# A change to a kernel

A Trainium2 kernel in Tile for eight cores. Each change is traced through the code before it is run; then its result is given, and at the end why.

## The reference

~~~python
import numpy as np
import jax
import jax.numpy as jnp
def _softmax(x, axis=-1):
    return jax.nn.softmax(x, axis=axis)
def _gelu(x):
    return jax.nn.gelu(x, approximate=True)
def _silu(x):
    return jax.nn.silu(x)
def _sigmoid(x):
    return jax.nn.sigmoid(x)
def _layernorm(x, axis=-1, eps=1e-05):
    m = jnp.mean(x, axis=axis, keepdims=True)
    v = jnp.var(x, axis=axis, keepdims=True)
    return (x - m) / jnp.sqrt(v + eps)
def _scatter_add(tgt, idx, src, axis=0):
    return tgt.at[idx].add(src)
def _segment_sum(src, seg, n):
    return jax.ops.segment_sum(src, seg, n)
kernel_name = 'mk_rec_standalone_d1_rec_r8_53cfa7'
def setup_float32(seed: int=0):
    np.random.seed(seed)
    _w = jnp.asarray
    def _rec_inputs():
        import jax
        import jax.numpy as jnp
        _rk = jax.random.key(0)
        r_x = -0.000392918 + 0.999932 * jax.random.normal(jax.random.fold_in(_rk, 1), (2048, 32, 64), jnp.float32)
        return r_x
    r_x = _rec_inputs()
    def _L0_rec_setup():
        import jax, jax.numpy as jnp
        import numpy as np
        BATCH = 1024
        NUM_FIELDS = 32
        EMBED_DIM = 64
        NUM_IX = NUM_FIELDS * (NUM_FIELDS - 1) // 2
        key = jax.random.key(0)
        kx, kk = jax.random.split(key)
        x = jax.random.normal(kx, (BATCH, NUM_FIELDS, EMBED_DIM), dtype=jnp.float32)
        fan = EMBED_DIM + EMBED_DIM
        limit = float(np.sqrt(6.0 / fan))
        kernel = jax.random.uniform(kk, (EMBED_DIM, NUM_IX, EMBED_DIM), dtype=jnp.float32, minval=-limit, maxval=limit)
        return {'x': x, 'kernel': kernel}
    _L0_rec_all = _L0_rec_setup()
    _L0_rec_in = {k: v for k, v in _L0_rec_all.items() if k in ('kernel',)}
    del _L0_rec_all
    return {'r_x': r_x, 'L0_rec_kernel': _L0_rec_in['kernel']}
def reference_float32(r_x, L0_rec_kernel):
    import jax
    import jax.numpy as jnp
    def _L0_rec_ref(x, kernel):
        import jax, jax.numpy as jnp
        import numpy as np
        BATCH = 1024
        NUM_FIELDS = 32
        EMBED_DIM = 64
        NUM_IX = NUM_FIELDS * (NUM_FIELDS - 1) // 2
        num_fields = x.shape[1]
        row, col = np.triu_indices(num_fields, k=1)
        p = x[:, row]
        q = x[:, col]
        out = jnp.einsum('bni,oni,bno->bn', p, kernel, q)
        return out
    y = _L0_rec_ref(r_x, L0_rec_kernel)
    return y
_drawn_inputs = setup_float32
def setup_float32(seed=0):
    import zlib
    import numpy as np
    out = dict(_drawn_inputs(seed))
    spreads = {}
    factors = {}
    for name, (base, spread) in spreads.items():
        noise = np.random.default_rng([zlib.crc32(name.encode()), seed]).standard_normal(out[name].shape)
        drawn = base * np.exp(spread * noise) if base else spread * noise
        out[name] = jnp.asarray(drawn.astype(out[name].dtype))
    for name, factor in factors.items():
        out[name] = (out[name] * factor).astype(out[name].dtype)
    return out
def setup_inputs():
    return {k: jnp.asarray(v).astype(jnp.bfloat16) for k, v in setup_float32(0).items()}
def reference(**inputs):
    out = reference_float32(**{k: v.astype(jnp.float32) for k, v in inputs.items()})
    return jax.tree.map(lambda v: v.astype(jnp.bfloat16), out)
~~~

## The kernel

This version passes the check below.

~~~python
import concourse.bass as bass
import concourse.tile as tile
from concourse import mybir
from concourse.masks import make_identity
from concourse.replica_groups import get_cc_xor_peer_info
F, E, B = 32, 64, 256
NIX = F * (F - 1) // 2
BF = mybir.dt.bfloat16
FP = mybir.dt.float32
MUL = mybir.AluOpType.mult
ET = mybir.EngineType
CHUNKS = [(13, 12, 14, 15, 9, 8, 7, 6), (3, 2, 1, 0), (5, 4), (11, 10)]
XP = ((0, 8), (8, 12), (12, 14), (14, 16))
HEAD = [[(13, 1), (13, 2)], [(12, 2), (12, 3)], [(12, 1), (14, 1)]]
def n0(r):
    return r * (F - 1) - r * (r - 1) // 2
def nof(r, c):
    return n0(r) + c - r - 1
def input_shard_spec():
    return {"r_x": (("core_a", "core_b", "hbm"), None, None)}
class Group:
    def __init__(self, ci):
        self.ci = ci
        self.cells = {}
        self.diag = False
def plan_chunk(ci, ks):
    ds = sorted({k // 2 for k in ks})
    last = ci == len(CHUNKS) - 1
    def group(tiles):
        g = Group(ci)
        for jj, (k, j) in enumerate(tiles):
            for h in range(2):
                g.cells[(h, jj)] = ("p", k, 2 * k + 2 * j + h)
        return g
    head = [[group(t)] for t in HEAD] if ci == 0 else []
    quads, lones, twos, ones = [], [], [], []
    for k in ks[4:] if ci == 0 else ks:
        t = [(k, j) for j in range(1, 16 - k)]
        if ci == 0:
            t.sort(reverse=True)
        while len(t) >= 4:
            quads.append([group(t[0:2]), group(t[2:4])])
            t = t[4:]
        if len(t) >= 2:
            twos.append(t[:2])
            t = t[2:]
        ones += t
        if len(twos) == 2:
            lo, hi = sorted(twos)
            twos = []
            quads.append([group([lo[0], hi[0]]), group([lo[1], hi[1]])])
    lones += [group(t) for t in twos]
    ones.sort(key=lambda t: ks.index(t[0]))
    lones += [group(sorted(ones[i:i + 2])) for i in range(0, len(ones), 2)]
    g = Group(ci)
    g.diag = True
    for i, d in enumerate(ds):
        g.cells[(i // 2, i % 2)] = ("d", d, None)
    lones.insert(0 if last else len(lones), g)
    items = head + quads + [[q] for q in lones]
    groups = [q for it in items for q in it]
    segs, w, col = [], 0, {}
    for d in ds:
        lo, hi = n0(4 * d), n0(4 * d + 4)
        if segs and segs[-1][1] == lo:
            segs[-1] = (segs[-1][0], hi, segs[-1][2])
        else:
            segs.append((lo, hi, w))
        for n in range(lo, hi):
            col[n] = w + n - lo
        w += hi - lo
    return groups, col, w, segs, items
UNITS = """
0 1 3 5 56 62 17 16 18 41+39 21 13 20 46 33 35+31 25+30 34 45 40+38 32 19+22 43 14+15 36 24 44 12+9 37 49 10
57 27+29 47 54+52 58 53+51 42 7+8 6 61 23 63 59+60 64 4 48+50 11 55 26+28 2
"""
ORDER = """
m0 c0 t12 m1 k12 t8 x0 k8 m2 c1 x1 M3 c2 m4 r1 x2 c4 x50 m8 c8 M5 m6 m7 p45 x3 r3 x45 t4 c6 m10 r2 x39 c7 c10
m11 k4 t0 m9 x38 c11 c9 m12 k0 M17 x47 m15 c12 r8 c15 r6 r7 m14 p27 x6 M16 c14 m19 x27 c19 p30 r9 r12 r4 x7
m23 c23 x23 M18 m13 c13 m24 r5 c24 p25 x8 r11 x41 r0 m22 M21 m30 c22 c30 r14 x11 p25 x10 m25 c25 M20 x21 m29
r23 r22 c29 m27 r21 p30 x12 r18 m28 c27 M33 r13 x16 c28 m34 c34 r25 p17 r10 x14 m26 r15 M45 m38 c26 c38 r16
r17 m37 r33 r19 m40 x32 p17 x18 c37 c40 x49 r45 M32 x28 m42 r26 r20 m39 r29 r34 c42 r27 m46 p37 x20 c39 M43 o0
x19 c46 m41 c41 r32 r30 m31 p9 x22 r40 c31 x13 r38 m35 x9 M36 r37 m48 p37 r41 c35 r39 m50 c48 r28 r46 c50 x24
M44 x15 m53 r43 r24 m56 c53 p46 x26 x46 m51 M49 c56 r42 c51 m55 p4 c55 r44 x29 r36 x36 m57 M47 r35 c57 r31 m54
p4 m52 r49 x33 r48 r50 x31 r47 M58 x48 o1 c54 m62 r51 r57 c52 c62 m59 x35 M61 r53 c59 m60 r58 x34 c60 x5 r52
r55 p43 r54 r56 o2 x40 m64 x43 c64 r62 m63 r61 c63 r59 x42 x44 r60 r63 r64 o3
"""
TR = {12: 2, 8: 4, 4: 4, 0: 4}
def schedule():
    units = [[int(g) for g in u.split("+")] for u in UNITS.split()]
    pooled, ops = {}, []
    for w in ORDER.split():
        op, a = w[0], int(w[1:])
        if op in "mM":
            ops.append(("mm1", a, op == "M"))
        elif op == "p":
            ops.append(("pool", a, pooled.get(a, 0)))
            pooled[a] = pooled.get(a, 0) + 1
        elif op == "x":
            ops.append(("mult", a, pooled.get(a, 0)))
        elif op == "o":
            ops += [("mine", a), ("send", a)]
        else:
            name = {"c": "copy", "r": "red", "t": "tr", "k": "xa"}[op]
            ops.append((name, a, TR[a]) if op in "tk" else (name, a))
    return ops, units
def kernel(tc, ins, outs):
    nc = tc.nc
    x, kern = ins["r_x"], ins["L0_rec_kernel"]
    out = outs[0]
    plans = [plan_chunk(ci, c) for ci, c in enumerate(CHUNKS)]
    xf = x[:, :, :].rearrange("(t p) f e -> t p (f e)", p=128)
    kap = kern[:, :, :]
    with tc.sbuf_pool(name="const", bufs=1) as cp, tc.sbuf_pool(name="st1", bufs=8) as st1, tc.sbuf_pool(name="st2", bufs=4) as st2, tc.sbuf_pool(name="pr1", bufs=16) as pr1, tc.sbuf_pool(name="pr2", bufs=8) as pr2, tc.psum_pool(name="sums", bufs=2) as accp, tc.psum_pool(name="mms", bufs=2) as mms, tc.psum_pool(name="mmd", bufs=1) as mmd:
        xa = cp.tile([128, 16, B], BF, name="xa")
        xd = cp.tile([128, 9, B], BF, name="xd")
        zero = cp.tile([128, 512], BF, name="zero")
        both = cp.tile([128, 2], BF, name="both")
        ident = cp.tile([128, 128], BF, name="ident")
        xn = [cp.tile([128, 2, (b - a) * 128], BF, name=f"xn{a}") for a, b in XP]
        make_identity(nc, ident[:])
        nc.vector.memset(zero[:, 0:128], 0.0)
        nc.vector.memset(zero[:, 128:512], 0.0)
        nc.vector.memset(both[:], 0.0)
        nc.vector.memset(both[0:64, 0:1], 1.0)
        nc.vector.memset(both[64:128, 1:2], 1.0)
        kts = {}
        def load_x(i, eng):
            a, b = XP[i]
            eng.dma_start(xn[i][:], xf[:, :, a * 128:b * 128].rearrange("t p f -> p t f"))
        def load_k(klo, khi, eng=nc.sync):
            nlo, nhi = n0(2 * klo), n0(2 * khi + 2)
            kt = cp.tile([128, nhi - nlo, E], BF, name=f"kt{klo}")
            for k in range(klo, khi + 1):
                kts[k] = (kt, nlo)
            src = bass.AP(kap.tensor, kap.offset + nlo * E, [[0, 2], [NIX * E, 64], [1, (nhi - nlo) * E]])
            eng.dma_start(kt[:].rearrange("p n e -> p (n e)"), src)
        def kw(r, c, h):
            kt, nlo = kts[r // 2]
            return kt[h * 64:h * 64 + 64, nof(r, c) - nlo, :]
        load_x(3, nc.sync)
        load_k(13, 15)
        load_x(2, nc.sync)
        load_k(12, 12)
        load_x(1, nc.sync)
        load_k(9, 9)
        load_k(8, 8)
        load_x(0, nc.sync)
        for k in (7, 6, 3):
            load_k(k, k)
        def load_xd(lo):
            a = lo * 8
            nc.sync.dma_start(xd[0:64, a // 2:a // 2 + 4, :], xa[0:64, a:a + 8:2, :])
            nc.sync.dma_start(xd[64:128, a // 2:a // 2 + 4, :], xa[0:64, a + 1:a + 8:2, :])
        mine = [cp.tile([128, 2, p[2]], BF, name=f"mine{ci}") for ci, p in enumerate(plans)]
        every = [cp.tile([128, 8, 2, p[2]], BF, name=f"every{ci}") for ci, p in enumerate(plans)]
        def transposes(k0, nk, pool, nm):
            tp = pool.tile([128, nk, B], BF, name=nm)
            i = [j for j, (a, b) in enumerate(XP) if a <= k0 < b][0]
            for k in range(nk):
                o = (k0 - XP[i][0] + k) * 128
                for t in range(2):
                    nc.tensor.transpose(tp[:, k, t * 128:t * 128 + 128], xn[i][:, t, o:o + 128], ident[:])
            return tp
        groups = [g for p in plans for g in p[0]]
        plan, units = schedule()
        where = {g: (u, i) for u, m in enumerate(units) for i, g in enumerate(m)}
        ng = len(groups)
        sums = {}
        prod, staged, src = {}, {}, {}
        def mm1(gi, direct):
            g = groups[gi]
            pool, nm = (mmd, "tpd") if direct else (mms, "tps")
            tp = pool.tile([128, 2, 2, B], FP, name=nm)
            src[gi] = tp
            for j in range(2):
                for p in range(2):
                    for h in range(2):
                        it = g.cells.get((h, j))
                        if it is None:
                            continue
                        dst = tp[p * 64:p * 64 + 64, h, j, :]
                        if it[0] == "p":
                            _, k, c = it
                            hs = h * 64
                            lhs = kw(2 * k + p, c, h)
                            rhs = xa[hs:hs + 64, c // 2, :]
                        else:
                            kk = 2 * it[1] + p
                            lhs = kw(2 * kk, 2 * kk + 1, 1)
                            rhs = xa[64:128, kk, :]
                        nc.tensor.matmul(dst, lhs, rhs, start=True, stop=True, skip_group_check=True)
        def partner(g):
            if g.diag:
                d = [it[1] for it in g.cells.values()]
                if len(d) == 4:
                    return xd[:, d[0]:d[0] + 6, :].rearrange("p (h j) b -> p h j b", j=3)[:, :, 0:2, :]
                return xd[:, d[0]:d[0] + len(d), :]
            ks = [g.cells[(0, j)][1] for j in range(len(g.cells) // 2)]
            if len(ks) == 1:
                return xa[:, ks[0]:ks[0] + 1, :].to_broadcast([128, 2, B])
            k0, k1 = ks
            ap = xa[:, k0:k0 + 1, :].to_broadcast([128, 2, B]) if k0 == k1 else xa[:, k0:k1 + 1:k1 - k0, :]
            return ap.unsqueeze(1).to_broadcast([128, 2, 2, B])
        def view(g, t, i=0):
            t = t[:, 2 * i:2 * i + 2]
            if g.diag and len(g.cells) < 4:
                return t.rearrange("p h j b -> p (h j) b")[:, 0:len(g.cells), :]
            if len(g.cells) == 2:
                return t[:, :, 0, :]
            return t
        def buf(d, u, pools, nm):
            if u not in d:
                n = len(units[u])
                d[u] = pools[n - 1].tile([128, 2 * n, 2, B], BF, name=f"{nm}{n}")
            return d[u]
        def stage(gi):
            u, i = where[gi]
            nc.scalar.copy(view(groups[gi], buf(staged, u, (st1, st2), "st"), i), view(groups[gi], src[gi]))
        def mult(u, lo, hi=None, eng=nc.vector):
            g = groups[units[u][0]]
            pr = buf(prod, u, (pr1, pr2), "pr")
            st = staged.get(u, src.get(units[u][0]))
            if g.diag or len(g.cells) < 4:
                return eng.tensor_tensor(view(g, pr), view(g, st), partner(g), op=MUL)
            hi = hi or 2 * len(units[u])
            x = partner(g)[:, 0:1]
            if hi - lo > 1:
                x = x.to_broadcast([128, hi - lo, 2, B])
            return eng.tensor_tensor(pr[:, lo:hi], st[:, lo:hi], x, op=MUL)
        def red(gi):
            g = groups[gi]
            ci = g.ci
            _, col, w, _, _ = plans[ci]
            if ci not in sums:
                sums[ci] = accp.tile([128, 2, 256], FP, name="sums")
                nc.tensor.matmul(sums[ci][:, :, 0:w], zero[:, 0:128], zero[:, 0:2 * w].rearrange("p (t n) -> p t n", t=2), start=True, stop=True, skip_group_check=True)
            u, i = where[gi]
            for (h, j), (kind, k, c) in sorted(g.cells.items()):
                r = (2 * k, 2 * k + 1) if kind == "p" else (4 * k, 4 * k + 2)
                a, b = (col[nof(q, c if kind == "p" else q + 1)] for q in r)
                for t in range(2):
                    nc.tensor.matmul(sums[ci][:, t, a:b + 1:b - a], prod[u][:, 2 * i + h, j, t * 128:t * 128 + 128], both[:], start=False, stop=True, skip_group_check=True)
        def send(cc, ci):
            for arm in tc.SwitchCoreId([ET.Pool, ET.SP], n=256):
                rank = arm.logical % 8
                infos = [get_cc_xor_peer_info(arm.logical % 128 ^ rank ^ r, r, node_id_4=arm.node_id_4) for r in range(1, 8)]
                if rank:
                    i = infos[rank - 1]
                    cc.remote_dma(every[ci][:, rank], mine[ci][:], remote_sem=cc.sems[ci], pid=i.peer_pid, routing_id=i.peer_routing_id, dma_engine_mask=i.peer_dma_mask)
                    continue
                for lo, hi, o in plans[ci][3]:
                    nc.sync.dma_start(out[:B, lo:hi].rearrange("(t p) n -> p t n", p=128), mine[ci][:, :, o:o + hi - lo])
                cc.wait_inc(cc.sems[ci], sum(bin(i.peer_dma_mask).count("1") for i in infos), acquire=[every[ci][:]])
                got = every[ci][:, 1:].rearrange("p r t n -> p (r t) n")
                for lo, hi, o in plans[ci][3]:
                    nc.sync.dma_start(out[B:, lo:hi].rearrange("(r p) n -> p r n", p=128), got[:, :, o:o + hi - lo])
        with tc.collective(replica_groups=[list(range(8))], shared_outs=[e[:] for e in every], sems=len(CHUNKS)) as cc:
            cc.wait_entry_barrier(synchronizes=[])
            with tc.manual_schedule(engines={ET.PE, ET.Activation, ET.DVE, ET.SP, ET.Pool}):
                warm = mmd.tile([128, 2, 512], FP, name="tpd")
                def dummies(n):
                    for i in range(n):
                        nc.tensor.matmul(warm[0:64, 0, 0:127], zero[:, 0:64], zero[:, 0:127], start=True, stop=True, skip_group_check=True)
                dummies(17)
                tt = transposes(14, 2, mms, "tps")
                dummies(5)
                nc.vector.tensor_copy(xa[:, 14:16, :], tt[:])
                pend, prev = {}, None
                for op, *a in plan:
                    if op == "mm1":
                        mm1(*a)
                    elif op == "copy":
                        stage(a[0])
                    elif op == "mult":
                        prev = mult(*a)
                    elif op == "pool":
                        ins = mult(a[0], a[1], a[1] + 1, nc.gpsimd)
                        if prev is not None:
                            tc.add_manual_dep(ins.ins, prev.ins.name, mybir.DependencyInfo(mybir.DependencyClass.Sync, mybir.DependencyReason.DATA), reason="shared SBUF port")
                    elif op == "send":
                        send(cc, a[0])
                    elif op == "red":
                        red(a[0])
                    elif op == "tr":
                        pend[("x", a[0])] = transposes(a[0], a[1], mmd, "tpd")
                    elif op == "xa":
                        nc.vector.tensor_copy(xa[:, a[0]:a[0] + a[1], :], pend[("x", a[0])][:])
                        if a[0] == 0:
                            load_xd(1)
                            load_xd(0)
                            for k in (2, 1, 0):
                                load_k(k, k)
                            load_k(4, 5)
                            load_k(10, 11)
                    elif op == "mine":
                        eng = nc.vector.tensor_copy if a[0] == len(CHUNKS) - 1 else nc.scalar.copy
                        eng(mine[a[0]][:], sums[a[0]][:, :, 0:plans[a[0]][2]])
~~~

## The check

Each version is built for the chip and then run in the instruction-level simulator with its race detector on. The run must end, and the outputs must be finite and agree with the reference within bounds. A version can fail by a data race, a semaphore race, a deadlock, NaN or inf, wrong values, a read of memory that it has not written, or a refusal by the build. The simulator fills memory that was never written with NaN and refuses most reads of bytes that still belong to an earlier tile. Tile gives a tile its slot at its first write; tiles of one tag take their slots in the order in which the code first writes them, while other ready work may be reordered; a deadlock over slots is found when the kernel is built.

## Change 1, to the kernel above

~~~diff
--- before.py
+++ after.py
@@ -71,19 +71,19 @@
         w += hi - lo
     return groups, col, w, segs, items
 UNITS = """
-0 1 3 5 56 62 17 16 18 41+39 21 13 20 46 33 35+31 25+30 34 45 40+38 32 19+22 43 14+15 36 24 44 12+9 37 49 10
-57 27+29 47 54+52 58 53+51 42 7+8 6 61 23 63 59+60 64 4 48+50 11 55 26+28 2
+0 1 3 7 56 62 15 13 18 39+38 22 17 27 46 30 34+35 32 24 45 33 37+41 21+19 43 14+16 42 23 44 10+11 29+25 54 9
+57 31+36 51 52+53 58 49+48 40 8 61 20 63 60+59 64 4 50+47 5+6 12 55 28+26 2
 """
 ORDER = """
-m0 c0 t12 m1 k12 t8 x0 k8 m2 c1 x1 M3 c2 m4 r1 x2 c4 x50 m8 c8 M5 m6 m7 p45 x3 r3 x45 t4 c6 m10 r2 x39 c7 c10
-m11 k4 t0 m9 x38 c11 c9 m12 k0 M17 x47 m15 c12 r8 c15 r6 r7 m14 p27 x6 M16 c14 m19 x27 c19 p30 r9 r12 r4 x7
-m23 c23 x23 M18 m13 c13 m24 r5 c24 p25 x8 r11 x41 r0 m22 M21 m30 c22 c30 r14 x11 p25 x10 m25 c25 M20 x21 m29
-r23 r22 c29 m27 r21 p30 x12 r18 m28 c27 M33 r13 x16 c28 m34 c34 r25 p17 r10 x14 m26 r15 M45 m38 c26 c38 r16
-r17 m37 r33 r19 m40 x32 p17 x18 c37 c40 x49 r45 M32 x28 m42 r26 r20 m39 r29 r34 c42 r27 m46 p37 x20 c39 M43 o0
-x19 c46 m41 c41 r32 r30 m31 p9 x22 r40 c31 x13 r38 m35 x9 M36 r37 m48 p37 r41 c35 r39 m50 c48 r28 r46 c50 x24
-M44 x15 m53 r43 r24 m56 c53 p46 x26 x46 m51 M49 c56 r42 c51 m55 p4 c55 r44 x29 r36 x36 m57 M47 r35 c57 r31 m54
-p4 m52 r49 x33 r48 r50 x31 r47 M58 x48 o1 c54 m62 r51 r57 c52 c62 m59 x35 M61 r53 c59 m60 r58 x34 c60 x5 r52
-r55 p43 r54 r56 o2 x40 m64 x43 c64 r62 m63 r61 c63 r59 x42 x44 r60 r63 r64 o3
+m0 t12 c0 m1 c1 k12 t8 x0 k8 m2 x1 c2 M3 x2 m4 c4 r0 m8 M7 m5 c8 x50 p38 x3 x38 m6 x44 r2 t4 k4 c5 m12 c6 m9
+c12 t0 m11 x46 c9 c11 k0 m10 M15 m14 c10 x47 c14 r3 r4 p27 r6 x6 m16 M13 m20 x27 c16 r10 c20 r12 r1 p30 m19 x7
+M18 c19 m17 m23 r7 x23 p30 x8 r15 x40 c17 m21 M22 c23 r9 m29 c21 r11 r16 m25 x11 p25 r13 c29 x10 x21 M27 c25
+p25 m28 x12 x28 c28 r18 m26 r20 r8 m31 c26 M30 c31 m32 r27 r5 r22 c32 p16 m36 c36 x14 M24 m37 x49 c37 r29 r19
+r14 m40 p16 x17 r30 r26 m45 M33 r32 c40 c45 x32 p37 m41 x19 r24 x18 r17 c41 m38 c38 r28 M43 m46 c46 o0 r31 m39
+m35 r33 r45 c39 x20 r23 c35 p9 x22 r21 m34 x13 M42 r41 x9 p37 c34 m50 c50 r43 r38 x24 x15 m47 r46 r36 c47 M44
+m49 c49 r39 p45 x26 r25 m56 c56 m48 M54 r34 r44 c48 x45 m55 c55 r40 r37 r42 p4 x29 r35 o1 m57 M51 m53 r50 x36
+p4 x33 r54 c57 c53 m52 r49 M58 x31 m62 c52 x48 r48 r57 x35 r56 m60 c62 c60 M61 m59 r55 r47 x34 r58 r52 r53 r51
+x5 m64 c59 m63 o2 r62 c64 p42 x39 r61 x42 r59 c63 x43 x41 r60 r64 r63 o3
 """
 TR = {12: 2, 8: 4, 4: 4, 0: 4}
 def schedule():
@@ -115,15 +115,21 @@
         xa = cp.tile([128, 16, B], BF, name="xa")
         xd = cp.tile([128, 9, B], BF, name="xd")
         zero = cp.tile([128, 512], BF, name="zero")
-        both = cp.tile([128, 2], BF, name="both")
+        pairs = cp.tile([128, 2], BF, name="pairs")
+        spread = {}
         ident = cp.tile([128, 128], BF, name="ident")
         xn = [cp.tile([128, 2, (b - a) * 128], BF, name=f"xn{a}") for a, b in XP]
         make_identity(nc, ident[:])
         nc.vector.memset(zero[:, 0:128], 0.0)
         nc.vector.memset(zero[:, 128:512], 0.0)
-        nc.vector.memset(both[:], 0.0)
-        nc.vector.memset(both[0:64, 0:1], 1.0)
-        nc.vector.memset(both[64:128, 1:2], 1.0)
+        nc.vector.memset(pairs[:], 0.0)
+        nc.vector.memset(pairs[0:64, 0:1], 1.0)
+        nc.vector.memset(pairs[64:128, 1:2], 1.0)
+        for k in (13, 12, 14, 15, 9, 8, 7, 6, 3, 2, 1, 0, 5, 4, 11, 10):
+            spread[k] = cp.tile([128, 63 - 2 * k], BF, name=f"spread{k}")
+            nc.gpsimd.memset(spread[k][:], 0.0)
+            nc.gpsimd.memset(spread[k][0:64, 0:1], 1.0)
+            nc.gpsimd.memset(spread[k][64:128, 62 - 2 * k:63 - 2 * k], 1.0)
         kts = {}
         def load_x(i, eng):
             a, b = XP[i]
@@ -166,7 +172,7 @@
         plan, units = schedule()
         where = {g: (u, i) for u, m in enumerate(units) for i, g in enumerate(m)}
         ng = len(groups)
-        sums = {}
+        sums, emitted = {}, {}
         prod, staged, src = {}, {}, {}
         def mm1(gi, direct):
             g = groups[gi]
@@ -234,13 +240,20 @@
             _, col, w, _, _ = plans[ci]
             if ci not in sums:
                 sums[ci] = accp.tile([128, 2, 256], FP, name="sums")
-                nc.tensor.matmul(sums[ci][:, :, 0:w], zero[:, 0:128], zero[:, 0:2 * w].rearrange("p (t n) -> p t n", t=2), start=True, stop=True, skip_group_check=True)
+                nc.tensor.matmul(sums[ci][:, :, 0:w], zero[:, 0:128], zero[:, 0:2 * w].rearrange("p (t n) -> p t n", t=2), start=True, stop=False, skip_group_check=True)
             u, i = where[gi]
-            for (h, j), (kind, k, c) in sorted(g.cells.items()):
-                r = (2 * k, 2 * k + 1) if kind == "p" else (4 * k, 4 * k + 2)
-                a, b = (col[nof(q, c if kind == "p" else q + 1)] for q in r)
+            emitted[ci] = emitted.get(ci, 0) + len(g.cells)
+            done = emitted[ci] == sum(len(q.cells) for q in groups if q.ci == ci)
+            for i2, ((h, j), (kind, k, c)) in enumerate(sorted(g.cells.items())):
+                fin = done and i2 == len(g.cells) - 1
                 for t in range(2):
-                    nc.tensor.matmul(sums[ci][:, t, a:b + 1:b - a], prod[u][:, 2 * i + h, j, t * 128:t * 128 + 128], both[:], start=False, stop=True, skip_group_check=True)
+                    wt = prod[u][:, 2 * i + h, j, t * 128:t * 128 + 128]
+                    if kind == "p":
+                        a = col[nof(2 * k, c)]
+                        nc.tensor.matmul(sums[ci][:, t, a:a + 63 - 2 * k], wt, spread[k][:], start=False, stop=fin, skip_group_check=True)
+                    else:
+                        a, b = col[n0(4 * k)], col[n0(4 * k + 2)]
+                        nc.tensor.matmul(sums[ci][:, t, a:b + 1:b - a], wt, pairs[:], start=False, stop=fin, skip_group_check=True)
         def send(cc, ci):
             for arm in tc.SwitchCoreId([ET.Pool, ET.SP], n=256):
                 rank = arm.logical % 8
~~~

### Trace

1. The diff, hunk by hunk.
 - `UNITS` and `ORDER`: regroup staged units and reorder all `m/M/c/x/p/r/t/k/o` operations. Tags touched: `tps`, `tpd`, `sums`, `st1`, `st2`, `pr1`, `pr2`.
 - Constants: `both` becomes `pairs`. Sixteen `spread{k}` tiles `[128, 63 - 2 * k]` are added, filled by `nc.gpsimd.memset`.
 - `emitted` counts cells per chunk.
 - `red`: the zeroing matmul gets `stop=False`. "p" cells write a contiguous run of `63 - 2 * k` columns using `spread[k]`; "d" cells keep the strided pair using `pairs`. `stop=fin` goes only on a chunk's last cell.

2. Group numbers under the new units.
 - Chunk 0: three head groups, quads k9 (3,4), k8 (5,6), mixed (7,8), k7 (9-12), k6 (13-16), lone 17, diagonal 18.
 - Chunk 1: k3 19-24, k2 25-30, k1 31-36, k0 37-42, mixed 43,44, lone 45, diagonal 46.
 - Chunk 2: k5 47-50, k4 51-54, mixed 55,56, lone 57, diagonal 58. Chunk 3: 59-62, diagonal 63, lone 64.
 - `mult` uses one partner for a joined unit, so its members must share it. 39+38 and 37+41 are k0; 34+35 and 31+36 are k1; 21+19 are k3; 29+25 and 28+26 are k2; 14+16 are k6; 10+11 are k7; 5+6 are k8; 52+53 are k4; 49+48 and 50+47 are k5; 60+59 are k11. Each pair agrees.

3. Does `ORDER` starve a PSUM slot?
 - `tpd` has one slot. M3 is unit 2, and `x2` precedes M7; M7 is unit 3, and `x3` precedes `t4`; `k4` precedes `t0`, and `k0` precedes M15. Then x6 precedes M13, x7 M18, x8 M22, x10 M27, x12 M30, x14 M24, x17 M33. Late: x33 precedes M58 and x35 precedes M61.
 - `tps` has two slots. First trips: `m8 ... m5 c8 ... m6` gives m6 the slot that c8 drains, and `c5 m12` does the same for m12.
 - `sums` has two slots. Reductions 0 to 18 all come before `o0`, with r17 among the last. Reductions 19 to 46 precede `o1`. Chunk 2's first reduction, r50, comes after both. All of 47 to 58 precede `o2`, and chunk 3's first, r62, follows `o2`. No cycle appears here.

4. Staging and products.
 - Could Pool touch PSUM? It must not. Its units 38, 27, 30, 25, 16, 37, 9, 45, 4 and 42 are groups 8, 10+11, 9, 23, 32, 40, 39+38, 50+47, 56 and 60+59. None is an `M`. Each has its needed `c` first: c8 before p38, c10 and c11 before p27, c32 before p16, c56 before p4, c60 before p42. The later `x42` follows c59.
 - `pr1` has 16 slots, and first writes through x11 number about 14, with reductions freeing several meanwhile. `st2` has 4; early units 46, 27, 23 and 21 are multiplied as later ones begin. No wait on a later instruction of the same queue was found.

5. Space. Bytes per partition before the new tiles: constants xa 8192, xd 4608, zero 1024, xn 8192, kt 496*64*2 = 63488, mine 1984, every 15872, ident 256; pools 16384, 16384, 32768, 32768. That is about 201,920, against roughly 212,992 usable. Spread tiles add the sum of 126-4k, 1536 bytes, or about 2 KiB if padded. The margin is about 9 KiB.

6. Are the new operands legal and written? `spread[k]` is bf16 in SBUF, written over its whole width by the first memset on Pool and then at two corners. All sixteen k are in the loop, so each lookup finds its tile. The moving width is at most 63 columns.

7. Are the wider outputs inside the tile? Each `sums` row has 256 fp32, so both t fill 2048 bytes, one bank.
 - Chunk 1 worst case: k=3, c=31. n0(6)=171, nof=195, 195+57=252, below 256.
 - k=2, c=31: 144+59=203. k=0, c=31: 30+63=93.
 - Chunk 0: k=14, c=31 has column 148, and 148+35=183.
 All stay within their t half. Columns past w (152 in chunk 0) are not covered by the zeroing matmul, but `first_mm` clears bits over the bank, as the Trainium skill's PSUM page states. Writes there overwrite, and `mine` reads only `0:w`. No NaN follows.

8. Does `stop=False` matter? The same page says `last_mm` behaves as 0x0. `done` becomes true on the last group of each chunk, and only the zeroing matmul starts a group. Closed.

9. Do the two ones in `spread[k]` fall where the pair of outputs lie? The old code placed them at `a = col[nof(2k, c)]` and `b = col[nof(2k+1, c)]`. With `n0(r) = r*31 - r(r-1)/2`, n0(2k+1)-n0(2k) = 31-2k, and the `c - r - 1` term drops by one, so b-a = 30-2k. Both rows lie in one segment, so `col` keeps that distance.
 The new tile puts its second one at `62 - 2 * k`, which is 32 columns too far.
 - First trip: k=13, c=28. a=138 and b=142, but the row-27 sum goes to 138+36=174, past w=152, and is lost.
 - Middle: k=2, c=31. a=144 and b=170; the sum lands on 144+58=202, a column belonging to another pair.
 - Last chunk: k=10, d=5, base n0(20)=430; k=10, c=22 has a=1 and b=11, yet the sum lands at 43, beyond w=38.
 Column b receives zeros from `spread` plus strays, never its own sum.

10. Check on the diagonal: nof(4k, 4k+1) equals n0(4k), so `col[n0(4k)]` and `col[n0(4k + 2)]` match the old pair. The first row of each "p" cell also remains right.

11. Weighing. No ordering, slot or bounds fault was found: a replaced schedule is the residual risk of an earlier stop. The misplaced one is certain on every schedule. It strips almost every odd-row output of its value and adds finite strays elsewhere. The forecast is finite but wrong values.

Verdict before the run: it gives wrong values (chance of passing: 2 in 100).

### Result

The version gave wrong values.

~~~text
AssertionError: relative error 9.004362e-01 > 2e-2
assert 0.9004362012359214 < 0.02
~~~

## Trying a fix

Step 9 found this fault: relative error 9.004362e-01 against 2e-2 comes from `spread[k]` holding its second one at `62 - 2 * k` where the outputs lie `30 - 2 * k` apart. A repair must give 31 - 2 * k columns in tile, memset and output slice alike.

~~~diff
--- before.py
+++ after.py
@@ -127,8 +127,8 @@
         nc.vector.memset(pairs[64:128, 1:2], 1.0)
         for k in (13, 12, 14, 15, 9, 8, 7, 6, 3, 2, 1, 0, 5, 4, 11, 10):
-            spread[k] = cp.tile([128, 63 - 2 * k], BF, name=f"spread{k}")
+            spread[k] = cp.tile([128, 31 - 2 * k], BF, name=f"spread{k}")
             nc.gpsimd.memset(spread[k][:], 0.0)
             nc.gpsimd.memset(spread[k][0:64, 0:1], 1.0)
-            nc.gpsimd.memset(spread[k][64:128, 62 - 2 * k:63 - 2 * k], 1.0)
+            nc.gpsimd.memset(spread[k][64:128, 30 - 2 * k:31 - 2 * k], 1.0)
         kts = {}
         def load_x(i, eng):
@@ -251,5 +251,5 @@
                     if kind == "p":
                         a = col[nof(2 * k, c)]
-                        nc.tensor.matmul(sums[ci][:, t, a:a + 63 - 2 * k], wt, spread[k][:], start=False, stop=fin, skip_group_check=True)
+                        nc.tensor.matmul(sums[ci][:, t, a:a + 31 - 2 * k], wt, spread[k][:], start=False, stop=fin, skip_group_check=True)
                     else:
                         a, b = col[n0(4 * k)], col[n0(4 * k + 2)]
~~~

The run ends at `b`: k=13, c=28 covers 138 to 142 and k=10, c=22 covers 1 to 11, all below w. Columns between receive exact zeros. The narrowest tile, k=15, has one column and no "p" cell reads it. Space shrinks and the schedule stays. Every group is reduced before its chunk's `o`. The remaining risk is a second value fault in the new grouping, which the large error could have hidden; the joined units share partners, so it is small. Chance of passing: 95 in 100.

The patched version passed the check.

The run confirms that the three patched lines bring all values within the bound, with no second fault hidden behind the first. It does not test any of the three lines alone, and the patched version was not run on a chip. The sentence "A repair must give 31 - 2 * k columns in tile, memset and output slice alike" is too strict. The position of the second one is what decides: with it at `30 - 2 * k`, the tile and slice could have kept `63 - 2 * k` columns, because the rest would only add zeros inside the bank (not run). The patch cures the fault, keeps the contiguous windows, the zeroing rule and the new schedule, and adds no order. No other place needs mending.

## Why change 1 failed

The rule comes from the index functions: `n0(2k+1) - n0(2k)` is 31-2k and the column offset within the row drops by one, so a window from `a` to `b` inclusive has 31-2k columns. The old slice `a:b + 1:b - a` took both ends from `col`, so no fixed offset could go wrong. The rule depends on nothing peculiar to the simulator, so a chip would also return wrong numbers (not run).

The trace in hindsight. The forecast before the run was right. Step 9 decided it, and its recounted columns hold.

Step 11: "strips almost every odd-row output" is too weak. Diagonal cells cover only rows `4 * k` and `4 * k + 2`, so every odd-row output is lost, 240 of 496.

Step 7: "Writes there overwrite" holds only for the first write to a column past w; later ones accumulate. Its conclusion stands, because `mine` reads `0:w`. In the patched version no window passes w.

Step 10: "remains right" holds for where the first row's sum is placed, not for the output there. Strays also land on even-row columns: with k=0, c=2 the row-1 sum goes to 1 + 62 = 63, the column of pair (2, 5).

The run of the change itself reached the comparison of values, which settles the doubt of step 5 about its space. The passing run of the patched version, on the same schedule, settles those of steps 3 and 4. The headroom in step 4 rested on a partial count of `pr1` and `st2` use.

To carry over. When a strided pair of output columns is replaced by a contiguous window holding ones at fixed offsets, recompute the distance between the two target columns from the index functions and compare it with the position of the second one, for a first, middle and last k.
